# A change to a kernel

A Trainium2 kernel in raw Bass. Each change is traced through the code before it is run; then its result is given, and at the end why.

## The inputs

From the reference program:

~~~python
kernel_name = 'mk_prb_d1_jaxref_r8_a6d265'
~~~

The reference program's inputs, by name, type and shape:

~~~text
L0_attn_x: float32 [16, 256, 128]
L0_attn_Wq: float32 [128, 128]
L0_attn_bq: float32 [128]
L0_attn_Wl: float32 [128, 32]
L0_attn_bl: float32 [32]
L0_attn_Wk: float32 [32, 128]
L0_attn_bk: float32 [128]
L0_attn_Wv: float32 [32, 128]
L0_attn_bv: float32 [128]
L0_attn_Wo: float32 [128, 128]
L0_attn_bo: float32 [128]
L0_ffn_Wq: float32 [128, 256]
L0_ffn_bq: float32 [256]
L0_ffn_bn_gamma: float32 [32]
L0_ffn_bn_beta: float32 [32]
L0_ffn_sub_key0: float32 [32, 16]
L0_ffn_sub_key1: float32 [32, 16]
L0_ffn_expert_down: float32 [128, 128]
L0_ffn_expert_up: float32 [128, 128]
~~~

## The kernel

This version passes the check below. Parts that the changes do not touch are left out, as marked.

~~~python
from contextlib import ExitStack
import numpy as np
import concourse.bass as bass
from concourse import mybir
F32 = mybir.dt.float32
BF16 = mybir.dt.bfloat16
ALU = mybir.AluOpType
ACT = mybir.ActivationFunctionType
AX = mybir.AxisListType.X
P = 128
NEG = -1.0e20
C_ID, C_AVG, C_GRP = 0, 128, 256
# ... lines 13 to 22 left out
def program(nc, x, Wq, bq, Wl, bl, Wk, bk, Wv, bv, Wo, bo,
            fWq, fbq, gamma, beta, key0, key1, down, up, const, scratch, out):
    B, S, D = x.shape
    T = B * S
    NT = T // P
    CH = 512
    NC = T // CH
    TC = CH // P
    BT = S // P
    L = Wl.shape[1]
    H, DH = 16, 8
    NPAIR = H // 2
    SCALE = float(DH) ** -0.5
    VC = DH + 1
    VT = 2 * H * VC
    FH, FQ = 8, 32
    G = 2 * FH
    NK = 32
    TOP = 4
    KP = NK + TOP
    E = down.shape[0]
    TERMS = 6
    ROWS = TERMS * DH
# ... lines 46 to 48 left out
    RING = 4
    LAG = 11
# ... lines 51 to 54 left out
    with ctx:
# ... lines 56 to 60 left out
        ident = cst[:, C_ID:C_ID + P]
        ident_b = ident.bitcast(BF16).rearrange("p (n a) -> p n a", a=2)[:, :, 1]
# ... lines 63 to 66 left out
        wo_sb = sb("wo_sb", [P, D])
# ... lines 68 to 70 left out
        vecs = sb("vecs", [P, 10])
# ... lines 72 to 75 left out
        kblk = sb("kblk", [P, 8, NK])
        x_sb = sb("x_sb", [P, NT, D])
        xnT = sb("xnT", [P, T])
        gT = xnT
        st6 = sb("st6", [P, NT, 6]); mv = sb("mv", [P, NT, 2])
        ve = sb("ve", [P, NT]); sd = sb("sd", [P, NT]); rs = sb('rs', [P, NT])
        nm = ve
        eps = sb("eps", [P, 1])
        vhat = sb("vhat", [P, VC + NT * VT])
# ... lines 85 to 87 left out
        fqT = sb("fqT", [P, 2, T])
        rn_t = sb("rn_t", [P, CH]); rn = sb("rn", [P, NT, G])
        QS = sb("QS", [P, RING, NPAIR, S], BF16)
        KS = sb("KS", [P, RING, NPAIR, S], BF16)
        negm = sb("negm", [P, 2, BT, 2, NPAIR])
        mpart = sb("mpart", [P, BT, 2, 2, NPAIR], BF16)
        mT = sb("mT", [2 * H, S], BF16)
        Eb = sb("Eb", [P, 4, 2 * BT * S])
        xn_sb = Eb[:, 0, :].rearrange("p (a t d) -> p a t d", a=2, t=TC)
        sq = [Eb[:, 1 - i, :].rearrange("p (r n) -> p r n", r=2) for i in range(2)]
        q32 = Eb[:, 2, :].rearrange("p (r n) -> p r n", r=2)
        r32 = Eb[:, 3, :].rearrange("p (r n) -> p r n", r=2)
        Osb = sb("Osb", [P, 2, S])
        rden = sb("rden", [P, BT * H]); on = sb("on", [P, BT, D]); onT = sb("onT", [P, S])
        ysb = sb("ysb", [P, 2, BT, D])
        NH = BT * FH
        s_sb = sb("s_sb", [P, NH, 2, KP]); r_sb = sb("r_sb", [P, NH, KP])
        top8 = sb("top8", [P, NH, 2, 8]); top4 = sb("top4", [P, NH, 8])
        ZW = NK + 3 * TOP
        z_sb = sb("z_sb", [P, NH, ZW])
        den = sb("den", [P, NH, 2]); dinv = sb("dinv", [P, NH, 2])
        cmp = sb("cmp", [P, NH, TOP, TOP]); cm2 = sb("cm2", [P, NH, TOP, 2])
        ties = sb("ties", [P, NH, 6]); rank = sb("rank", [P, 4, NH, TOP])
        p0 = sb("p0", [P, NH, TOP]); p0s = sb("p0s", [P, NH, 2]); p0r = sb("p0r", [P, 3, NH])
# ... lines 112 to 117 stand in the diff
        psO, psM = bank[0][:, :], bank[1][:, :]
        psX = [psO, SI[1][:, 512:1024]]
        psQ, psK, psV = SJ[:, 0:512], SJ[:, 512:1024], SI[1][:, 0:512]
        psW = psQ
# ... lines 122 to 130 stand in the diff
            "ba bb bc bd bn dve_step "
            "ff sq n2 n2c n2r n2s rnT rn g g_ev "
            "si mx mh ms mt mt_ev mrow "
            "sj ex pv o_ev ct rd on onp onT "
            "fs fs_ev t8 t4 mr z ze es fd fe "
            "cmp c2 tie rk sel p0 ps p1 p2 dd fa rest "
            "pr last_pr wt wg y fin st0 st1 xb").split()
        s = {n: sem("s_" + n) for n in names}
        s_x = [sem(f"s_x{c}") for c in range(NC)]
        s_load = [sem(f"s_load{i}") for i in range(RING)]
        VSPLIT = 5
# ... lines 142 to 148 stand in the diff
            return col(v).unsqueeze(0).to_broadcast([4, FQ, 1])
        W0LOADS = [(cst[:, :], const), (wl_sb[:, :], Wl), (wkv_in[:, 0, :], Wk), (wkv_in[:, 1, :], Wv),
                   (vecs[0:L, 6:7], col(bl))]
        WLOADS = [(fwq_sb[:, :], fWq), (wq_sb[:, :], Wq), (vecs[:, 0:1], col(bq)), (vecs[:, 1:2], col(bk)),
                  (vecs[:, 7:8], col(bv)), (vecs[:, 4:5], col(fbq[0:P])), (vecs[:, 5:6], col(fbq[P:2 * P]))]
        W2LOADS = [(vecs[:, 2:3], four(gamma)), (vecs[:, 3:4], four(beta)),
                   (wo_sb[:, :], Wo), (down_sb[:, :], down), (up_sb[:, :], up),
                   (keys[:, 0, :], key0), (keys[:, 1, :], key1),
                   (bo_sb[:, :], bo.rearrange("(a n) -> a n", a=1).to_broadcast([P, D]))]
        NW0, NW, NW2 = (16 * len(w) for w in (W0LOADS, WLOADS, W2LOADS))
        NSPILL = 2 * PARTS
        NLOAD = 2 * sum(len(runs) for runs in RUNS)
        @block.sync
        def _(sp):
            for c in range(NC):
                sp.dma_start(x_sb[:, TC * c:TC * (c + 1), :], xt[:, TC * c:TC * (c + 1), :]).then_inc(s_x[c], 16)
                if c == 0:
                    for dst, src in W0LOADS:
                        sp.dma_start(dst, src).then_inc(s["w0"], 16)
                if c == 1:
                    for dst, src in WLOADS:
                        sp.dma_start(dst, src).then_inc(s["w"], 16)
            for dst, src in W2LOADS:
                sp.dma_start(dst, src).then_inc(s["w2"], 16)
            for e in range(2):
                r0 = 64 * e + ROWS
                ones = KS[r0:r0 + 2, :, :, :].rearrange("p a r n -> p (a r n)").bitcast(F32)
                sp.dma_start(ones.rearrange("p (a n) -> p a n", n=32),
                             const[0:2, C_ONE:C_END].unsqueeze(1).to_broadcast([2, RING * NPAIR * S // 64, 32])).then_inc(s["kone"], 16)
# ... lines 178 to 186 left out
            def load(b, e):
# ... lines 188 to 191 left out
                for t, dst in ((0, QS[:, b % RING]), (1, KS[:, b % RING])):
                    for term, part, length in RUNS[t]:
                        r0 = 64 * e + DH * term
                        src = scratch[t, c, NPAIR * e:NPAIR * (e + 1), part:part + length].rearrange("r a d n -> (a d) r n")
# ... lines 196 to 219 left out
        def _(act):
            A = nc.scalar.activation
            def first_part(c, t):
                nm = "qk"[t]
# ... lines 224 to 227 left out
            def second_part(c, t):
                nm = "qk"[t]
# ... lines 230 to 279 left out
            for slot in range(NSLOT):
                k = slot % 8
                if FILTER <= slot < FILTER + NC:
# ... lines 283 to 288 left out
                    A(sq[c % 2], fqT[:, :, c * CH:(c + 1) * CH], ACT.Square,
                      bias=bnv[:, 8:9], scale=bnv[:, 7:8]).then_inc(s["sq"], 1)
# ... lines 291 to 313 left out
                if k == 7 and 0 <= ba < B:
                    act.wait_ge(s["onp"], ba + 1)
                    if ba >= 1:
                        act.wait_ge(s["y"], ba)
                    A(onT[:, :], psM[:, 0:S], ACT.Identity, bias=vecs[:, 9:10]).then_inc(s["onT"], 1)
                by = (slot - LAG - 13) // 8
                if k == 0 and 0 <= by < B:
                    act.wait_ge(s["y"], by + 1)
                    if by >= 2:
                        act.wait_ge(s[f"st{by % 2}"], 16 * (by // 2))
                    A(ysb[:, by % 2, :, :].rearrange("p t d -> p (t d)"), psM[:, 0:S], ACT.Copy).then_inc(s["fin"], 1)
                n = slot - LAG
                if 0 <= n < NPAIR * B:
                    act.wait_ge(s["sj"], n + 1)
                    if n >= 4:
                        act.wait_ge(s["pv"], (n - 4) // 2 + 1)
                    elif n == 0:
# ... lines 331 to 333 left out
                    A(Eb[:, n % 4, :], SJ[:, :], ACT.Exp).then_inc(s["ex"], 1)
                if k == 0 and 0 <= b < B:
                    act.wait_ge(s["mt"], b + 1)
                    if b >= 1:
                        act.wait_ge(s["mrow"], 32 * b)
                    A(mT[:, :], psM[0:2 * H, 0:S], ACT.Copy).then_inc(s["mt_ev"], 1)
                if k == 6 and slot < NPAIR * B:
                    fb = fqT[:, :, slot // 8 * S:(slot // 8 + 1) * S]
                    A(fb, fb, ACT.Identity, bias=bnv[:, 8:9], scale=bnv[:, 7:8]).then_inc(s["ff"], 1)
                if slot == FILTER + NC:
                    act.wait_ge(s["n2r"], NC // 2)
                    A(rn_t[:, :], rn_t[:, :], ACT.Sqrt).then_inc(s["n2s"], 1)
# ... lines 346 to 351 stand in the diff
            turn = nc.tensor.transpose
            def project_qk(c):
                xc = xnT[:, c * CH:(c + 1) * CH]
                pe.wait_ge(s["xnT"], c + 1)
                if c >= 1:
                    pe.wait_ge(s["q_ev"], c)
                mm(psQ, wq_sb[:, :], xc, start=True, stop=True).then_inc(s["q"], 1)
                if c >= 1:
                    pe.wait_ge(s["k_ev"], c)
                mm(psK, wkv[:, 0, :], xc, start=True, stop=True).then_inc(s["k"], 1)
            def project_f(c):
                for r in range(2):
# ... lines 364 to 366 left out
                    mm(psF[i % 3], fwq_sb[:, r * P:(r + 1) * P], xnT[:, c * CH:(c + 1) * CH],
                       start=True, stop=True).then_inc(s["f"], 1)
            def project_v(c):
                xc = xnT[:, c * CH:(c + 1) * CH]
                if c >= 1:
                    pe.wait_ge(s["v_ev"], c)
                for t in range(TC):
                    last = mm(psV[:, t * P:(t + 1) * P], xc[:, t * P:(t + 1) * P], wkv[:, 1, :], start=True, stop=True)
                last.then_inc(s["v"], 1)
            def turn_x(c):
                pe.wait_ge(s["xn"], c + 1)
                if c >= 2:
                    pe.wait_ge(s["xnT"], c - 1)
                for t in range(TC):
                    last = turn(psX[c % 2][:, t * P:(t + 1) * P], xn_sb[:, c % 2, t, :], ident)
                last.then_inc(s["xT"], 1)
            pe.wait_ge(s["w0"], NW0)
# ... lines 384 to 407 left out
            pe.wait_ge(s["xnT"], NC)
# ... lines 409 to 412 left out
            pe.wait_ge(s["w2"], NW2)
            mm(psX[1][:, 0:E], down_sb[:, :], ident, start=True, stop=True).then_inc(s["dT"], 1)
            def si(n):
                b, pr = n // NPAIR, n % NPAIR
                if pr == 0:
                    pe.wait_ge(s_load[b % RING], 16 * NLOAD * (b // RING + 1))
                if n == 0:
                    pe.wait_ge(s["f_ev"], 2 * NC)
                elif n == 1:
                    pe.wait_ge(s["v_ev"], NC)
                    pe.wait_ge(s["downT"], 1)
                else:
                    pe.wait_ge(s["mx"], n - 1)
                for t in range(BT):
                    for e in range(2):
                        r = slice(64 * e, 64 * e + ROWS)
                        last = mm(SI[n % 2][:, (e * BT + t) * S:(e * BT + t + 1) * S],
                                  QS[r, b % RING, pr, t * P:(t + 1) * P], KS[r, b % RING, pr, :], start=True, stop=True)
                last.then_inc(s["si"], 1)
            def norms(c):
                pe.wait_ge(s["sq"], c + 1)
                if c >= 2 and c % 2 == 0:
                    pe.wait_ge(s["n2c"], c // 2)
                for r in range(2):
                    at = C_GRP + 120 - G * (c % 2) - 8 * r
                    for j in range(TC):
                        last = mm(psN[32 * j:32 * j + 32, (c // 2) * P:(c // 2 + 1) * P], cst[:, at:at + 32],
# ... lines 440 to 445 stand in the diff
                if slot == 0:
                    bn_variance()
                if slot == FILTER + NC + 1:
                    pe.wait_ge(s["n2s"], 1)
                    for t in range(NC // 2):
# ... lines 451 to 492 stand in the diff
                    norms(slot - FILTER)
                c = slot
                if c < NC:
                    if c >= 2:
                        pe.wait_ge(s["g_ev"], c - 1)
                    else:
                        pe.wait_ge(s["q_ev"], NC)
                        pe.wait_ge(s["k_ev"], NC)
                        pe.wait_ge(s["downT"], 1)
                    mm(psG[c % 2], downT[:, :], xnT[:, c * CH:(c + 1) * CH], start=True, stop=True).then_inc(s["g"], 1)
                if slot == 3:
                    pe.wait_ge(s["krep"], 1)
                    mm(psM[:, 0:NK], keys_rep[:, :, :, :].rearrange("k h a d -> k (h a d)"), cst[0:NK, 0:NK],
# ... lines 506 to 572 stand in the diff
            step = [0]
            V.memset(eps[:, :], LN_EPS).then_inc(s["eps"], 1)
            V.memset(vhat[:, VC + VSPLIT * TC * VT:], 0.0).then_inc(s["vzero2"], 1)
            dve.wait_ge(s["vzero2"], 1)
            V.memset(v_tiles(VSPLIT, NC)[:, :, DH:VC], 1.0).then_inc(s["vone"], 1)
            def chain(i):
                step[0] += 1
                i.then_inc(s["dve_step"], 1)
                dve.wait_ge(s["dve_step"], step[0])
            def q_ev(c):
                dve.wait_ge(s["q"], c + 1)
                if c == 0:
                    dve.wait_ge(s["w"], NW)
# ... lines 586 to 588 left out
                V.tensor_scalar(q32[:, 0, :], psQ, vecs[:, 0:1], SCALE, ALU.add, ALU.mult).then_inc(s["q_ev"], 1)
            def k_ev(c):
# ... lines 591 to 594 left out
                V.tensor_scalar(q32[:, 1, :], psK, vecs[:, 8:9], None, ALU.add).then_inc(s["k_ev"], 1)
            def v_rows(c):
                dve.wait_ge(s["v"], c + 1)
                if c == 0:
                    dve.wait_ge(s["vone"], 2)
                V.tensor_copy(v_tiles(c, c + 1)[:, :, 0:DH], psV.rearrange("p (n v) -> p n v", v=DH)).then_inc(s["v_ev"], 1)
# ... lines 601 to 618 left out
                V.tensor_copy(xnT[:, c * CH:(c + 1) * CH], psX[c % 2]).then_inc(s["xnT"], 1)
# ... lines 620 to 679 left out
            for slot in range(NSLOT):
                k = slot % 8
                b = slot // 8 - 1
                if slot < NPAIR * B:
                    bb, pr = slot // NPAIR, slot % NPAIR
# ... lines 685 to 687 left out
                    V.tensor_reduce(negm[:, bb % 2, :, :, pr].rearrange("p t e -> p e t"),
                                    SI[slot % 2][:, :].rearrange("p (e t j) -> p e t j", e=2, j=S),
                                    axis=AX, op=ALU.max, negate=True).then_inc(s["mx"], 1)
# ... lines 691 to 696 left out
                    V.tensor_tensor(wgT[:, :], psM[:, 0:S], gT[:, b * S:(b + 1) * S], ALU.mult).then_inc(s["wg"], 1)
                b = (slot - LAG - 10) // 8
                if k == 5 and 0 <= b < B:
                    dve.wait_ge(s["ct"], b + 1)
                    ct = psM.rearrange("p (c r) -> p c r", r=32)[:, :, 0:2 * VC].rearrange("p c (u v) -> p c u v", u=2)
# ... lines 702 to 715 left out
                if slot == FILTER + NC + 1:
# ... lines 717 to 720 left out
                    last.then_inc(s["rn"], 1)
                if k in (2, 3) and 0 <= b < B:
                    t = k - 2
                    dve.wait_ge(s["fs_ev"], 2 * b + t + 1)
                    if b >= 1:
                        dve.wait_ge(s["sel"], b)
                        dve.wait_ge(s["t4"], 2 * b)
                    for h in range(FH * t, FH * (t + 1)):
                        for a in range(2):
                            last = V.max(top8[:, h, a, :], s_sb[:, h, a, 0:NK])
                    last.then_inc(s["t8"], 1)
                if k == 6 and 0 <= b < B:
                    dve.wait_ge(s["ze"], b + 1)
                    if b >= 1:
                        dve.wait_ge(s["fa"], b)
                        dve.wait_ge(s["rest"], b)
                    V.tensor_reduce(den[:, :, :], z_sb[:, :, NK + TOP:ZW].rearrange("p h (a k) -> p h a k", a=2),
                                    axis=AX, op=ALU.add).then_inc(s["fd"], 1)
                    dve.wait_ge(s["fd"], b + 1)
                    V.reciprocal(dinv[:, :, :], den[:, :, :]).then_inc(s["fe"], 1)
                if k in (4, 5, 6, 7) and 0 <= b < B:
                    quarter = k - 4
                    t = quarter // 2
                    dve.wait_ge(s["t4"], 2 * b + t + 1)
                    if b >= 1:
                        dve.wait_ge(s["pr"], 4 * b - 2 * (1 - t))
                    for h in range(NH // 4 * quarter, NH // 4 * (quarter + 1)):
                        last = V.match_replace(r_sb[:, h, :], top4[:, h, :], s_sb[:, h, 1, :], NEG)
                    last.then_inc(s["mr"], 1)
                b = slot // 8 - 2
                if k == 0 and 0 <= b < B:
                    dve.wait_ge(s["ze"], b + 1)
# ... lines 753 to 769 stand in the diff
            TT = V.tensor_tensor
            V.memset(vhat[:, 0:VC + VSPLIT * TC * VT], 0.0).then_inc(s["vzero"], 1)
            pool.wait_ge(s["vzero"], 1)
            V.memset(v_tiles(0, VSPLIT)[:, :, DH:VC], 1.0).then_inc(s["vone"], 1)
            V.memset(s_sb[:, :, :, NK:KP], NEG)
            V.memset(top4[:, :, TOP:8], NEG).then_inc(s["pad"], 1)
            def residues(c):
                for t, nm in enumerate(("q", "k")):
                    pool.wait_ge(s["hi_" + nm], c + 1)
                    if c >= 1:
                        pool.wait_ge(s["lo_" + nm], c)
                        pool.wait_ge(s["mid_" + nm], c)
                    TT(r32[:, t, :], q32[:, t, :], parts[:, c % 2, t, 0, :], ALU.subtract).then_inc(s["r_" + nm], 1)
                pool.wait_ge(s["mid_q"], c + 1)
                TT(parts[:, c % 2, 0, 2, :], r32[:, 0, :], parts[:, c % 2, 0, 1, :], ALU.subtract).then_inc(s["lo_q"], 1)
                pool.wait_ge(s["mid_k"], c + 1)
                TT(parts[:, c % 2, 1, 2, :], r32[:, 1, :], parts[:, c % 2, 1, 1, :], ALU.subtract).then_inc(s["lo_k"], 1)
            for c in range(NC):
                residues(c)
                if c == 2:
                    pool.wait_ge(s["w2"], NW2)
                    TT(keys_sq[:, :, :], keys[:, :, :], keys[:, :, :], ALU.mult).then_inc(s["kn1"], 1)
# ... lines 792 to 794 left out
                if c == 6:
                    pool.wait_ge(s["kn5"], 1)
                    for h in range(4):
                        last = TT(keys_rep[:, h, :, :], keys[:, :, :],
                                  keys_n[:, :, 0:1].to_broadcast([NK, 2, 16]), ALU.mult)
                    last.then_inc(s["krep"], 1)
            for slot in range(NSLOT):
# ... lines 802 to 809 left out
                if k in (2, 3) and 0 <= b < B:
                    t = k - 2
                    hs = slice(FH * t, FH * (t + 1))
# ... lines 813 to 815 left out
                    V.tensor_copy(top4[:, hs, 0:TOP], top8[:, hs, 1, 0:TOP]).then_inc(s["t4"], 1)
                if k == 3 and 0 <= b < B:
# ... lines 818 to 824 left out
                    rb = rn[:, BT * b:BT * (b + 1), :].rearrange("p t (h a) -> p (t h) a", a=2)
# ... lines 826 to 831 left out
                    first = s_sb[:, :, 0, 0:TOP]
                    best = top8[:, :, 0, 0:TOP]
# ... lines 834 to 839 left out
                    V.tensor_scalar(cmp[:, :, :, :], cmp[:, :, :, :], 0.0, None, ALU.is_gt).then_inc(s["cmp"], 1)
                    pool.wait_ge(s["tie"], 2 * b + 1)
                    V.tensor_scalar(ties[:, :, :], ties[:, :, :], 0.0, None, ALU.is_equal).then_inc(s["tie"], 1)
# ... lines 843 to 845 left out
                    TT(rank[:, 0, :, :], cm2[:, :, :, 0], cm2[:, :, :, 1], ALU.add).then_inc(s["rk"], 1)
                    pool.wait_ge(s["tie"], 2 * b + 2)
                    for i, (lo, n, at) in enumerate(((1, 3, 0), (2, 2, 3), (3, 1, 5))):
                        pool.wait_ge(s["rk"], 4 * b + i + 1)
                        TT(rank[:, 0, :, lo:TOP], rank[:, 0, :, lo:TOP], ties[:, :, at:at + n], ALU.add).then_inc(s["rk"], 1)
                    pool.wait_ge(s["rk"], 4 * b + 4)
                    V.tensor_scalar(rank[:, 1, :, :], rank[:, 0, :, :], float(TOP), None, ALU.is_lt).then_inc(s["sel"], 1)
                if k == 6 and 0 <= b < B:
                    pool.wait_ge(s["ze"], b + 1)
                    pool.wait_ge(s["sel"], b + 1)
                    TT(p0[:, :, :], rank[:, 1, :, :], z_sb[:, :, NK:NK + TOP], ALU.mult).then_inc(s["p0"], 1)
                    pool.wait_ge(s["p0"], b + 1)
                    TT(p0s[:, :, :], p0[:, :, 0:2], p0[:, :, 2:4], ALU.add).then_inc(s["ps"], 1)
                    pool.wait_ge(s["ps"], b + 1)
                    TT(p0r[:, 0, :], p0s[:, :, 0], p0s[:, :, 1], ALU.add).then_inc(s["p1"], 1)
                    pool.wait_ge(s["fe"], b + 1)
                    TT(dd[:, :], dinv[:, :, 0], dinv[:, :, 1], ALU.mult).then_inc(s["dd"], 1)
                    pool.wait_ge(s["p1"], b + 1)
                    TT(p0r[:, 1, :], den[:, :, 0], p0r[:, 0, :], ALU.subtract).then_inc(s["p2"], 1)
                    pool.wait_ge(s["dd"], b + 1)
                    TT(a0[:, :, :], p0[:, :, :], dd[:, :].unsqueeze(2).to_broadcast([P, NH, TOP]), ALU.mult)\
                        .then_inc(s["fa"], 1)
                    pool.wait_ge(s["p2"], b + 1)
                    TT(p0r[:, 2, :], p0r[:, 1, :], dinv[:, :, 0], ALU.mult).then_inc(s["rest"], 1)
                bm = slot // 8
                if k == 7 and bm < B:
                    pool.wait_ge(s["mx"], NPAIR * (bm + 1))
                    if bm >= 1:
                        pool.wait_ge(s["mt"], bm)
                    most = negm[:, bm % 2, :, :, :]
                    V.tensor_copy(mpart[:, :, :, 0, :], most).then_inc(s["mh"], 1)
# ... lines 877 to 883 stand in the diff
                    if b >= 1:
                        pool.wait_ge(s["wt"], 2 * b - 1 + t)
                    hs = slice(FH * t, FH * (t + 1))
                    TT(prod[:, t, :, :, :], r_sb[:, hs, 0:NK].unsqueeze(2).to_broadcast([P, FH, TOP, NK]),
                       a0[:, hs, :].unsqueeze(3).to_broadcast([P, FH, TOP, NK]), ALU.mult).then_inc(s["pr"], 1)
                    pool.wait_ge(s["pr"], 4 * b + 2 * t + 1)
# ... lines 890 to 895 stand in the diff
BY_HEAD = ("L0_attn_Wq", "L0_attn_bq", "L0_attn_Wk", "L0_attn_bk")
def head_order(a):
    return a.reshape(-1, 2, 2, 2, 2, 8).transpose(0, 3, 1, 4, 2, 5).reshape(a.shape)
def kernel(**inputs):
    import concourse.bacc as bacc
    from concourse.bass_utils import run_bass_kernel_spmd
    nc = bacc.Bacc("TRN2", target_bir_lowering=False, num_devices=1)
    arrays, args = {}, []
    for name in NAMES:
        a = np.asarray(inputs[name])
        a = np.ascontiguousarray(head_order(a) if name in BY_HEAD else a)
        arrays[name] = a
# ... lines 908 to 915 left out
~~~

## The check

Each version is built for the chip and then run in the instruction-level simulator with its race detector on. The run must end, and the outputs must be finite and agree with the reference within bounds. A version can fail by a data race, a semaphore race, a deadlock, NaN or inf, wrong values, a read of memory that it has not written, or a refusal by the build. The simulator fills memory that was never written with NaN and refuses most reads of bytes that still belong to an earlier tile.

## Change 1, to the kernel above

~~~diff
--- before.py
+++ after.py
@@ -112,6 +112,8 @@
         dd = sb("dd", [P, NH]); a0 = sb("a0", [P, NH, TOP])
         prod = sb("prod", [P, BT, FH, TOP, NK])
         wgT = sb("wgT", [P, S])
+        s_last = fqT[:, 0, 0:NH * 2 * KP].rearrange("p (h a k) -> p h a k", a=2, k=KP)
+        wgT_last = fqT[:, 1, 0:S]
         SI = [ctx.enter_context(nc.psum_tensor(f"SI{i}", [P, 1024], F32)) for i in range(2)]
         SJ = ctx.enter_context(nc.psum_tensor("SJ", [P, 1024], F32))
         bank = [ctx.enter_context(nc.psum_tensor(f"bank{i}", [P, 512], F32)) for i in range(2)]
@@ -122,9 +124,12 @@
         psF = [SI[0][:, 0:512], SI[0][:, 512:1024], psM]
         psN = psO
         psG = [SJ[:, 0:512], SJ[:, 512:1024]]
+        psS = [SI[0][:, 0:512], SI[0][:, 512:1024]]
+        psT, psC, psP = SI[0][:, 0:S], SI[1][:, 0:512], SI[0][:, 512:512 + S]
+        psY = SJ[:, :].rearrange("p (t z) -> p t z", t=2)[:, :, 0:D]
         FILTER = 2
         names = (
-            "w0 w w2 eps stats aggr std rstd nm xn xT xnT vzero vzero2 vone kone pad "
+            "w0 w w2 eps stats aggr std rstd nm xn xT xnT vzero vzero2 vone kone pad pad2 "
             "wl wl_ev wkv wkv_ev q q_ev k k_ev v v_ev f f_ev f_st "
             "hi_q hi_k r_q r_k mid_q mid_k lo_q lo_k spill0 spill1 "
             "kn1 kn2 kn3 kn4 kn5 krep kmm kblk dT downT "
@@ -142,7 +147,11 @@
         def v_tiles(c0, c1):
             return vhat[:, VC + c0 * TC * VT:VC + c1 * TC * VT].rearrange("p (n v) -> p n v", v=2 * VC)
         block = ctx.enter_context(nc.Block())
-        NSLOT = NPAIR * B + LAG + 6
+        NSLOT = NPAIR * B
+        N0 = NSLOT - LAG
+        LB = B - 1
+        def second(n):
+            return SJ if n <= N0 else (SJ, SI[1], SI[0])[(n - N0) % 3]
         def col(v):
             return v.rearrange("(p a) -> p a", a=1)
         def four(v):
@@ -346,6 +355,53 @@
                 if k == 5 and 0 <= b < B:
                     act.wait_ge(s["z"], b + 1)
                     A(z_sb[:, :, :], z_sb[:, :, :], ACT.Exp).then_inc(s["ze"], 1)
+            def weights(n):
+                act.wait_ge(s["sj"], n + 1)
+                act.wait_ge(s["pv"], (n - 4) // 2 + 1)
+                A(Eb[:, n % 4, :], second(n)[:, :], ACT.Exp).then_inc(s["ex"], 1)
+            def last_scores(t):
+                act.wait_ge(s["fs"], 2 * LB + t + 1)
+                A(s_last[:, FH * t:FH * (t + 1), :, 0:NK].rearrange("p h a k -> p (h a) k"),
+                  psS[t].rearrange("p (g k) -> p g k", k=NK), ACT.Copy).then_inc(s["fs_ev"], 1)
+            def outputs(q):
+                act.wait_ge(s["pv"], 2 * q + 2)
+                act.wait_ge(s["ct"], q // 2)
+                A(Osb[:, q % 2, :], psO[:, (q % 2) * S:(q % 2 + 1) * S], ACT.Copy).then_inc(s["o_ev"], 1)
+            def heads_turned(b, src):
+                act.wait_ge(s["onp"], b + 1)
+                act.wait_ge(s["y"], b)
+                A(onT[:, :], src, ACT.Identity, bias=vecs[:, 9:10]).then_inc(s["onT"], 1)
+            def finished(b, src):
+                act.wait_ge(s["y"], b + 1)
+                act.wait_ge(s[f"st{b % 2}"], 16 * (b // 2))
+                A(ysb[:, b % 2, :, :], src, ACT.Copy).then_inc(s["fin"], 1)
+            in_bank = psM[:, 0:S].rearrange("p (t d) -> p t d", d=D)
+            finished(LB - 2, in_bank)
+            act.wait_ge(s["pad2"], 1)
+            last_scores(0)
+            weights(N0)
+            act.wait_ge(s["mt"], B)
+            act.wait_ge(s["mrow"], 32 * LB)
+            A(mT[:, :], psM[0:2 * H, 0:S], ACT.Copy).then_inc(s["mt_ev"], 1)
+            last_scores(1)
+            weights(N0 + 1)
+            outputs(2 * LB - 2)
+            for n in range(N0 + 2, N0 + 5):
+                weights(n)
+            outputs(2 * LB - 1)
+            weights(N0 + 5)
+            act.wait_ge(s["z"], B)
+            A(z_sb[:, :, :], z_sb[:, :, :], ACT.Exp).then_inc(s["ze"], 1)
+            for n in range(N0 + 6, N0 + 9):
+                weights(n)
+            outputs(2 * LB)
+            weights(N0 + 9)
+            heads_turned(LB - 1, psM[:, 0:S])
+            weights(N0 + 10)
+            finished(LB - 1, in_bank)
+            outputs(2 * LB + 1)
+            heads_turned(LB, psP)
+            finished(LB, psY)
         @block.tensor
         def _(pe):
             mm = nc.tensor.matmul
@@ -440,6 +496,84 @@
                                   sq[c % 2][:, r, j * P:(j + 1) * P], start=(c % 2 + r == 0), stop=(c % 2 + r == 2),
                                   tile_position=(0, 32 * j), skip_group_check=True)
                 last.then_inc(s["n2"], 1)
+            def sj(n):
+                b, pr = n // NPAIR, n % NPAIR
+                if pr == 0:
+                    pe.wait_ge(s["mrow"], 32 * (b + 1))
+                if n == 0:
+                    pe.wait_ge(s["kone"], 32)
+                    pe.wait_ge(s["g_ev"], NC)
+                elif n <= N0:
+                    pe.wait_ge(s["ex"], n)
+                elif n == N0 + 1:
+                    pe.wait_ge(s["mx"], NSLOT)
+                elif n == N0 + 2:
+                    pe.wait_ge(s["fs_ev"], 2 * B)
+                else:
+                    pe.wait_ge(s["ex"], n - 2)
+                for t in range(BT):
+                    for e in range(2):
+                        r = slice(64 * e, 64 * e + ROWS + 2)
+                        last = mm(second(n)[:, (e * BT + t) * S:(e * BT + t + 1) * S],
+                                  KS[r, b % RING, pr, t * P:(t + 1) * P],
+                                  QS[r, b % RING, pr, :], start=True, stop=True)
+                last.then_inc(s["sj"], 1)
+            def values(g):
+                b = g // 4
+                pe.wait_ge(s["ex"], 2 * g + 2)
+                q, u = g // 2, g % 2
+                if g == 0:
+                    pe.wait_ge(s["rn"], 1)
+                    pe.wait_ge(s["v_ev"], NC)
+                elif q >= 2 and u == 0:
+                    pe.wait_ge(s["o_ev"], q - 1)
+                for t in range(BT):
+                    for c in range(4):
+                        h = 8 * (q % 2) + 2 * c + u
+                        v0 = VC + (BT * b + t) * VT + 2 * VC * h - VC * u
+                        e0 = ((c % 2) * BT + t) * S
+                        last = mm(psO[32 * c:32 * c + 2 * VC, (q % 2) * S:(q % 2 + 1) * S], vhat[:, v0:v0 + 2 * VC],
+                                  Eb[:, (2 * g + c // 2) % 4, e0:e0 + S], start=(u + t == 0), stop=(u + t == BT),
+                                  tile_position=(0, 32 * c), skip_group_check=True)
+                last.then_inc(s["pv"], 1)
+            def turn_maxima(b):
+                pe.wait_ge(s["ms"], b + 1)
+                if b >= 2:
+                    pe.wait_ge(s["fin"], b - 1)
+                for t in range(BT):
+                    last = mm(psM[0:2 * H, t * P:(t + 1) * P], mpart[:, t, :, :, :].rearrange("p e a r -> p (e a r)"),
+                              ident_b, start=True, stop=True)
+                last.then_inc(s["mt"], 1)
+            def scores(b, t, dst):
+                tok = (BT * b + t) * P
+                for r in range(2):
+                    last = mm(dst[:, 256 * r:256 * (r + 1)], fqT[:, r, tok:tok + P],
+                              kblk[:, :, :].rearrange("p g k -> p (g k)"), start=True, stop=True)
+                last.then_inc(s["fs"], 1)
+            def turn_products(t, dst):
+                for h in range(FH):
+                    last = mm(dst[:, t * P:(t + 1) * P], prod[:, t, h, :, :].rearrange("p i j -> p (i j)"), ident,
+                              start=(h == 0), stop=(h == FH - 1), is_transpose=True)
+                last.then_inc(s["wt"], 1)
+            def turn_outputs(b, dst):
+                pe.wait_ge(s["o_ev"], 2 * (b + 1))
+                pe.wait_ge(s["wg"], b + 1)
+                for t in range(BT):
+                    for q in range(2):
+                        last = turn(dst[:, (2 * t + q) * P:(2 * t + q + 1) * P], Osb[:, q, t * P:(t + 1) * P], ident)
+                last.then_inc(s["ct"], 1)
+            def turn_heads(b, dst):
+                pe.wait_ge(s["on"], b + 1)
+                for t in range(BT):
+                    last = turn(dst[:, t * P:(t + 1) * P], on[:, t, :], ident)
+                last.then_inc(s["onp"], 1)
+            def finish(b):
+                pe.wait_ge(s["onT"], b + 1)
+                for t in range(BT):
+                    mm(psM[:, t * D:(t + 1) * D], onT[:, t * P:(t + 1) * P], wo_sb[:, :], start=True, stop=False)
+                    mm(psM[:, t * D:(t + 1) * D], wgT[:, t * P:(t + 1) * P], up_sb[:, :], start=False, stop=False)
+                    last = mm(psM[:, t * D:(t + 1) * D], ident, x_sb[:, BT * b + t, :], start=False, stop=True)
+                last.then_inc(s["y"], 1)
             si(0)
             for slot in range(NSLOT):
                 k = slot % 8
@@ -451,42 +585,11 @@
                         last = turn(psN[:, t * P:(t + 1) * P], rn_t[:, t * P:(t + 1) * P], ident)
                     last.then_inc(s["rnT"], 1)
                 n = slot - LAG
-                if 0 <= n < NPAIR * B:
-                    b, pr = n // NPAIR, n % NPAIR
-                    if pr == 0:
-                        pe.wait_ge(s["mrow"], 32 * (b + 1))
-                    if n >= 1:
-                        pe.wait_ge(s["ex"], n)
-                    else:
-                        pe.wait_ge(s["kone"], 32)
-                        pe.wait_ge(s["g_ev"], NC)
-                    for t in range(BT):
-                        for e in range(2):
-                            r = slice(64 * e, 64 * e + ROWS + 2)
-                            last = mm(SJ[:, (e * BT + t) * S:(e * BT + t + 1) * S],
-                                      KS[r, b % RING, pr, t * P:(t + 1) * P],
-                                      QS[r, b % RING, pr, :], start=True, stop=True)
-                    last.then_inc(s["sj"], 1)
+                if n >= 0:
+                    sj(n)
                 m = slot - LAG - 3
-                if m >= 0 and m % 2 == 0 and m // 2 < 4 * B:
-                    g = m // 2
-                    b = g // 4
-                    pe.wait_ge(s["ex"], 2 * g + 2)
-                    q, u = g // 2, g % 2
-                    if g == 0:
-                        pe.wait_ge(s["rn"], 1)
-                        pe.wait_ge(s["v_ev"], NC)
-                    elif q >= 2 and u == 0:
-                        pe.wait_ge(s["o_ev"], q - 1)
-                    for t in range(BT):
-                        for c in range(4):
-                            h = 8 * (q % 2) + 2 * c + u
-                            v0 = VC + (BT * b + t) * VT + 2 * VC * h - VC * u
-                            e0 = ((c % 2) * BT + t) * S
-                            last = mm(psO[32 * c:32 * c + 2 * VC, (q % 2) * S:(q % 2 + 1) * S], vhat[:, v0:v0 + 2 * VC],
-                                      Eb[:, (2 * g + c // 2) % 4, e0:e0 + S], start=(u + t == 0), stop=(u + t == BT),
-                                      tile_position=(0, 32 * c), skip_group_check=True)
-                    last.then_inc(s["pv"], 1)
+                if m >= 0 and m % 2 == 0:
+                    values(m // 2)
                 if slot < NPAIR * B - 1:
                     si(slot + 1)
                 if FILTER <= slot < FILTER + NC:
@@ -506,67 +609,79 @@
                        start=True, stop=True).then_inc(s["kmm"], 1)
                 b = slot // 8 - 1
                 if k == 0 and 0 <= b < B:
-                    pe.wait_ge(s["ms"], b + 1)
-                    if b >= 2:
-                        pe.wait_ge(s["fin"], b - 1)
-                    for t in range(BT):
-                        last = mm(psM[0:2 * H, t * P:(t + 1) * P], mpart[:, t, :, :, :].rearrange("p e a r -> p (e a r)"),
-                                  ident_b, start=True, stop=True)
-                    last.then_inc(s["mt"], 1)
+                    turn_maxima(b)
                 if k in (1, 2) and 0 <= b < B:
-                    t = k - 1
-                    if b == 0 and t == 0:
+                    if b == 0 and k == 1:
                         pe.wait_ge(s["kblk"], 1)
-                    if t == 0:
+                    if k == 1:
                         pe.wait_ge(s["mt_ev"], b + 1)
                         pe.wait_ge(s["ff"], b + 1)
                     else:
                         pe.wait_ge(s["fs_ev"], 2 * b + 1)
-                    tok = (BT * b + t) * P
-                    for r in range(2):
-                        last = mm(psM[:, 256 * r:256 * (r + 1)], fqT[:, r, tok:tok + P],
-                                  kblk[:, :, :].rearrange("p g k -> p (g k)"), start=True, stop=True)
-                    last.then_inc(s["fs"], 1)
+                    scores(b, k - 1, psM)
                 b = (slot - LAG - 8) // 8
                 if k in (3, 4) and 0 <= b < B:
                     t = k - 3
-                    if b < B - 1 or t == 0:
-                        pe.wait_ge(s["pr"], 4 * b + 2 * t + 2)
-                    else:
-                        pe.wait_ge(s["last_pr"], 2)
+                    pe.wait_ge(s["pr"], 4 * b + 2 * t + 2)
                     if t == 0:
-                        if b + 1 < B:
-                            pe.wait_ge(s["fs_ev"], 2 * (b + 2))
-                        else:
-                            pe.wait_ge(s["fin"], b)
-                    for h in range(FH):
-                        last = mm(psM[:, t * P:(t + 1) * P], prod[:, t, h, :, :].rearrange("p i j -> p (i j)"), ident,
-                                  start=(h == 0), stop=(h == FH - 1), is_transpose=True)
-                    last.then_inc(s["wt"], 1)
+                        pe.wait_ge(s["fs_ev"], 2 * (b + 2))
+                    turn_products(t, psM)
                 b = (slot - LAG - 10) // 8
                 if k == 5 and 0 <= b < B:
-                    pe.wait_ge(s["o_ev"], 2 * (b + 1))
-                    pe.wait_ge(s["wg"], b + 1)
-                    for t in range(BT):
-                        for q in range(2):
-                            last = turn(psM[:, (2 * t + q) * P:(2 * t + q + 1) * P], Osb[:, q, t * P:(t + 1) * P], ident)
-                    last.then_inc(s["ct"], 1)
+                    turn_outputs(b, psM)
                 b = (slot - LAG - 11) // 8
                 if k == 6 and 0 <= b < B:
-                    pe.wait_ge(s["on"], b + 1)
-                    for t in range(BT):
-                        last = turn(psM[:, t * P:(t + 1) * P], on[:, t, :], ident)
-                    last.then_inc(s["onp"], 1)
+                    turn_heads(b, psM)
                 b = (slot - LAG - 12) // 8
                 if k == 7 and 0 <= b < B:
-                    pe.wait_ge(s["onT"], b + 1)
                     if b == 0:
                         pe.wait_ge(s["xb"], 4)
-                    for t in range(BT):
-                        mm(psM[:, t * D:(t + 1) * D], onT[:, t * P:(t + 1) * P], wo_sb[:, :], start=True, stop=False)
-                        mm(psM[:, t * D:(t + 1) * D], wgT[:, t * P:(t + 1) * P], up_sb[:, :], start=False, stop=False)
-                        last = mm(psM[:, t * D:(t + 1) * D], ident, x_sb[:, BT * b + t, :], start=False, stop=True)
-                    last.then_inc(s["y"], 1)
+                    finish(b)
+            pe.wait_ge(s["mx"], NSLOT - 1)
+            pe.wait_ge(s["ff"], B)
+            for t in range(BT):
+                scores(LB, t, psS[t])
+            sj(N0)
+            turn_maxima(LB)
+            values(4 * LB - 3)
+            sj(N0 + 1)
+            sj(N0 + 2)
+            values(4 * LB - 2)
+            pe.wait_ge(s["mt_ev"], B)
+            pe.wait_ge(s["pr"], 4 * LB - 2)
+            turn_products(0, psM)
+            sj(N0 + 3)
+            sj(N0 + 4)
+            sj(N0 + 5)
+            values(4 * LB - 1)
+            pe.wait_ge(s["pr"], 4 * LB)
+            turn_products(1, psM)
+            sj(N0 + 6)
+            turn_outputs(LB - 1, psM)
+            values(4 * LB)
+            sj(N0 + 7)
+            sj(N0 + 8)
+            values(4 * LB + 1)
+            sj(N0 + 9)
+            turn_heads(LB - 1, psM)
+            sj(N0 + 10)
+            values(4 * LB + 2)
+            finish(LB - 1)
+            pe.wait_ge(s["ex"], N0 + 9)
+            pe.wait_ge(s["last_pr"], 2)
+            turn_products(0, psT)
+            values(4 * LB + 3)
+            pe.wait_ge(s["last_pr"], 4)
+            turn_products(1, psT)
+            turn_outputs(LB, psC)
+            for t in range(BT):
+                mm(psY[:, t, :], wgT_last[:, t * P:(t + 1) * P], up_sb[:, :], start=True, stop=False)
+                mm(psY[:, t, :], ident, x_sb[:, BT * LB + t, :], start=False, stop=False)
+            turn_heads(LB, psP)
+            pe.wait_ge(s["onT"], B)
+            for t in range(BT):
+                last = mm(psY[:, t, :], onT[:, t * P:(t + 1) * P], wo_sb[:, :], start=False, stop=True)
+            last.then_inc(s["y"], 1)
         @block.vector
         def _(dve):
             V = nc.vector
@@ -753,17 +868,83 @@
                     dve.wait_ge(s["mr"], 4 * b + 4)
                     V.scalar_tensor_tensor(r_sb[:, :, 0:NK], r_sb[:, :, 0:NK], NEG, z_sb[:, :, 0:NK],
                                            ALU.is_equal, ALU.mult).then_inc(s["es"], 1)
-                if k == 1 and b == B - 1:
-                    dve.wait_ge(s["fa"], B)
-                    dve.wait_ge(s["es"], B)
-                    dve.wait_ge(s["wt"], 2 * b)
-                    V.tensor_tensor(prod[:, 1, :, :, :], r_sb[:, FH:NH, 0:NK].unsqueeze(2).to_broadcast([P, FH, TOP, NK]),
-                                    a0[:, FH:NH, :].unsqueeze(3).to_broadcast([P, FH, TOP, NK]), ALU.mult)\
-                        .then_inc(s["last_pr"], 1)
-                    dve.wait_ge(s["last_pr"], 1)
-                    dve.wait_ge(s["rest"], B)
-                    lastx = prod[:, 1, :, TOP - 1, NK - 1]
-                    V.tensor_tensor(lastx, lastx, p0r[:, 2, FH:NH], ALU.add).then_inc(s["last_pr"], 1)
+            def gated(b, src, dst):
+                dve.wait_ge(s["wt"], 2 * (b + 1))
+                V.tensor_tensor(dst[:, :], src, gT[:, b * S:(b + 1) * S], ALU.mult).then_inc(s["wg"], 1)
+            def normalised(b, src):
+                dve.wait_ge(s["ct"], b + 1)
+                ct = src.rearrange("p (c r) -> p c r", r=32)[:, :, 0:2 * VC].rearrange("p c (u v) -> p c u v", u=2)
+                dve.wait_ge(s["onp"], b)
+                V.reciprocal(rden[:, :].rearrange("p (c u) -> p c u", u=2), ct[:, :, :, DH]).then_inc(s["rd"], 1)
+                dve.wait_ge(s["rd"], b + 1)
+                V.tensor_tensor(on[:, :, :].rearrange("p t (c u v) -> p (t c) u v", u=2, v=DH), ct[:, :, :, 0:DH],
+                                rden[:, :].rearrange("p (c u) -> p c u", u=2).unsqueeze(3).to_broadcast([P, BT * H // 2, 2, DH]),
+                                ALU.mult).then_inc(s["on"], 1)
+            def second_half(b):
+                dve.wait_ge(s["ze"], b + 1)
+                dve.wait_ge(s["mr"], 4 * b + 4)
+                V.scalar_tensor_tensor(r_sb[:, :, 0:NK], r_sb[:, :, 0:NK], NEG, z_sb[:, :, 0:NK],
+                                       ALU.is_equal, ALU.mult).then_inc(s["es"], 1)
+            second_half(LB - 1)
+            dve.wait_ge(s["sel"], LB)
+            dve.wait_ge(s["t4"], 2 * LB)
+            for t in range(2):
+                dve.wait_ge(s["fs_ev"], 2 * LB + t + 1)
+                for h in range(FH * t, FH * (t + 1)):
+                    for a in range(2):
+                        last = V.max(top8[:, h, a, :], s_last[:, h, a, 0:NK])
+                last.then_inc(s["t8"], 1)
+            for t in range(2):
+                dve.wait_ge(s["t4"], 2 * LB + t + 1)
+                dve.wait_ge(s["pr"], 4 * LB - 2 * (1 - t))
+                for h in range(FH * t, FH * (t + 1)):
+                    last = V.match_replace(r_sb[:, h, :], top4[:, h, :], s_last[:, h, 1, :], NEG)
+                last.then_inc(s["mr"], 2)
+            dve.wait_ge(s["y"], LB - 1)
+            gated(LB - 1, psM[:, 0:S], wgT)
+            first = s_last[:, :, 0, 0:TOP]
+            best = top8[:, :, 0, 0:TOP]
+            dve.wait_ge(s["t8"], 2 * B)
+            V.tensor_tensor(cmp[:, :, :, :], best.unsqueeze(2).to_broadcast([P, NH, TOP, TOP]),
+                            first.unsqueeze(3).to_broadcast([P, NH, TOP, TOP]), ALU.subtract).then_inc(s["cmp"], 1)
+            V.tensor_tensor(ties[:, :, 0:3], first[:, :, 1:4], first[:, :, 0:3], ALU.subtract)
+            V.tensor_tensor(ties[:, :, 3:5], first[:, :, 2:4], first[:, :, 0:2], ALU.subtract)
+            V.tensor_tensor(ties[:, :, 5:6], first[:, :, 3:4], first[:, :, 0:1], ALU.subtract).then_inc(s["tie"], 1)
+            dve.wait_ge(s["cmp"], 2 * LB + 1)
+            V.tensor_scalar(cmp[:, :, :, :], cmp[:, :, :, :], 0.0, None, ALU.is_gt).then_inc(s["cmp"], 1)
+            dve.wait_ge(s["tie"], 2 * LB + 1)
+            V.tensor_scalar(ties[:, :, :], ties[:, :, :], 0.0, None, ALU.is_equal).then_inc(s["tie"], 1)
+            dve.wait_ge(s["cmp"], 2 * LB + 2)
+            V.tensor_tensor(cm2[:, :, :, :], cmp[:, :, :, 0:2], cmp[:, :, :, 2:4], ALU.add).then_inc(s["c2"], 1)
+            dve.wait_ge(s["c2"], LB + 1)
+            V.tensor_tensor(rank[:, 0, :, :], cm2[:, :, :, 0], cm2[:, :, :, 1], ALU.add).then_inc(s["rk"], 1)
+            dve.wait_ge(s["tie"], 2 * LB + 2)
+            for i, (lo, n, at) in enumerate(((1, 3, 0), (2, 2, 3), (3, 1, 5))):
+                dve.wait_ge(s["rk"], 4 * LB + i + 1)
+                V.tensor_tensor(rank[:, 0, :, lo:TOP], rank[:, 0, :, lo:TOP], ties[:, :, at:at + n], ALU.add).then_inc(s["rk"], 1)
+            dve.wait_ge(s["rk"], 4 * LB + 4)
+            V.tensor_scalar(rank[:, 1, :, :], rank[:, 0, :, :], float(TOP), None, ALU.is_lt).then_inc(s["sel"], 1)
+            second_half(LB)
+            dve.wait_ge(s["fa"], LB)
+            dve.wait_ge(s["rest"], LB)
+            V.tensor_reduce(den[:, :, :], z_sb[:, :, NK + TOP:ZW].rearrange("p h (a k) -> p h a k", a=2),
+                            axis=AX, op=ALU.add).then_inc(s["fd"], 1)
+            dve.wait_ge(s["fd"], B)
+            V.reciprocal(dinv[:, :, :], den[:, :, :]).then_inc(s["fe"], 1)
+            normalised(LB - 1, psM)
+            dve.wait_ge(s["fa"], B)
+            dve.wait_ge(s["es"], B)
+            dve.wait_ge(s["wt"], 2 * LB)
+            for t in range(2):
+                hs = slice(FH * t, FH * (t + 1))
+                V.tensor_tensor(prod[:, t, :, :, :], r_sb[:, hs, 0:NK].unsqueeze(2).to_broadcast([P, FH, TOP, NK]),
+                                a0[:, hs, :].unsqueeze(3).to_broadcast([P, FH, TOP, NK]), ALU.mult).then_inc(s["last_pr"], 1)
+                dve.wait_ge(s["last_pr"], 2 * t + 1)
+                dve.wait_ge(s["rest"], B)
+                lastx = prod[:, t, :, TOP - 1, NK - 1]
+                V.tensor_tensor(lastx, lastx, p0r[:, 2, hs], ALU.add).then_inc(s["last_pr"], 1)
+            gated(LB, psT, wgT_last)
+            normalised(LB, psC)
         @block.gpsimd
         def _(pool):
             V = nc.gpsimd
@@ -877,7 +1058,7 @@
                     pool.wait_ge(s["mh"], bm + 1)
                     TT(mpart[:, :, :, 1, :], most, mpart[:, :, :, 0, :], ALU.subtract).then_inc(s["ms"], 1)
                 b = slot // 8 - 2
-                if k in (0, 1) and 0 <= b < B and not (b == B - 1 and k == 1):
+                if k in (0, 1) and 0 <= b < B:
                     t = k
                     pool.wait_ge(s["fa"], b + 1)
                     pool.wait_ge(s["es"], b + 1)
@@ -890,6 +1071,50 @@
                     pool.wait_ge(s["rest"], b + 1)
                     lastx = prod[:, t, :, TOP - 1, NK - 1]
                     TT(lastx, lastx, p0r[:, 2, hs], ALU.add).then_inc(s["pr"], 1)
+                if slot == 68:
+                    pool.wait_ge(s["fs"], 10)
+                    V.memset(s_last[:, :, :, NK:KP], NEG).then_inc(s["pad2"], 1)
+            b = LB
+            for t in range(2):
+                hs = slice(FH * t, FH * (t + 1))
+                if t == 0:
+                    pool.wait_ge(s["fa"], b)
+                    pool.wait_ge(s["es"], b)
+                pool.wait_ge(s["wt"], 2 * b - 3 + t)
+                TT(prod[:, t, :, :, :], r_sb[:, hs, 0:NK].unsqueeze(2).to_broadcast([P, FH, TOP, NK]),
+                   a0[:, hs, :].unsqueeze(3).to_broadcast([P, FH, TOP, NK]), ALU.mult).then_inc(s["pr"], 1)
+                pool.wait_ge(s["pr"], 4 * b - 3 + 2 * t)
+                pool.wait_ge(s["rest"], b)
+                lastx = prod[:, t, :, TOP - 1, NK - 1]
+                TT(lastx, lastx, p0r[:, 2, hs], ALU.add).then_inc(s["pr"], 1)
+                pool.wait_ge(s["t8"], 2 * b + t + 1)
+                pool.wait_ge(s["mr"], 4 * b)
+                V.tensor_copy(top4[:, hs, 0:TOP], top8[:, hs, 1, 0:TOP]).then_inc(s["t4"], 1)
+            pool.wait_ge(s["fs_ev"], 2 * b + 2)
+            pool.wait_ge(s["fd"], b)
+            pool.wait_ge(s["p0"], b)
+            rb = rn[:, BT * b:BT * (b + 1), :].rearrange("p t (h a) -> p (t h) a", a=2)
+            def each(a, n):
+                return rb[:, :, a:a + 1].to_broadcast([P, NH, n])
+            TT(z_sb[:, :, NK:NK + TOP], s_last[:, :, 0, 0:TOP], each(0, TOP), ALU.mult)
+            TT(z_sb[:, :, NK + TOP:NK + 2 * TOP], top8[:, :, 0, 0:TOP], each(0, TOP), ALU.mult)
+            TT(z_sb[:, :, NK + 2 * TOP:ZW], top8[:, :, 1, 0:TOP], each(1, TOP), ALU.mult)
+            TT(z_sb[:, :, 0:NK], s_last[:, :, 1, 0:NK], each(1, NK), ALU.mult).then_inc(s["z"], 1)
+            pool.wait_ge(s["ze"], b + 1)
+            pool.wait_ge(s["sel"], b + 1)
+            TT(p0[:, :, :], rank[:, 1, :, :], z_sb[:, :, NK:NK + TOP], ALU.mult).then_inc(s["p0"], 1)
+            pool.wait_ge(s["p0"], b + 1)
+            TT(p0s[:, :, :], p0[:, :, 0:2], p0[:, :, 2:4], ALU.add).then_inc(s["ps"], 1)
+            pool.wait_ge(s["ps"], b + 1)
+            TT(p0r[:, 0, :], p0s[:, :, 0], p0s[:, :, 1], ALU.add).then_inc(s["p1"], 1)
+            pool.wait_ge(s["fe"], b + 1)
+            TT(dd[:, :], dinv[:, :, 0], dinv[:, :, 1], ALU.mult).then_inc(s["dd"], 1)
+            pool.wait_ge(s["p1"], b + 1)
+            TT(p0r[:, 1, :], den[:, :, 0], p0r[:, 0, :], ALU.subtract).then_inc(s["p2"], 1)
+            pool.wait_ge(s["dd"], b + 1)
+            TT(a0[:, :, :], p0[:, :, :], dd[:, :].unsqueeze(2).to_broadcast([P, NH, TOP]), ALU.mult).then_inc(s["fa"], 1)
+            pool.wait_ge(s["p2"], b + 1)
+            TT(p0r[:, 2, :], p0r[:, 1, :], dinv[:, :, 0], ALU.mult).then_inc(s["rest"], 1)
 NAMES = ["L0_attn_x", "L0_attn_Wq", "L0_attn_bq", "L0_attn_Wl", "L0_attn_bl", "L0_attn_Wk", "L0_attn_bk",
          "L0_attn_Wv", "L0_attn_bv", "L0_attn_Wo", "L0_attn_bo", "L0_ffn_Wq", "L0_ffn_bq", "L0_ffn_bn_gamma",
          "L0_ffn_bn_beta", "L0_ffn_sub_key0", "L0_ffn_sub_key1", "L0_ffn_expert_down", "L0_ffn_expert_up"]
~~~

### Trace

1. Hunks in order.
 - Two views over `fqT`: `s_last` (half 0, `NH*2*KP` columns) and `wgT_last` (half 1, 256 columns).
 - PSUM views `psS`, `psT`, `psC`, `psP`, `psY` over SI0, SI1, SJ. New semaphore `pad2`.
 - `NSLOT = NPAIR*B`, `N0`, `LB`, `second(n)`.
 - ACT tail. PE helpers, shortened PE loop, PE tail.
 - DVE: the in-loop last product goes, a tail comes (ranking, gating, normalising).
 - Pool: the `k == 1` exclusion goes, a `pad2` memset at slot 68 and a tail come.

2. Sizes. `Eb` against `SJ` gives 2·BT·S = 1024, so S=256, BT=2. `rn_t` has 512 columns and `NC // 2` transposes of 128, so NC=8, T=4096, B=16. NSLOT=128, N0=117, LB=15, NH=16, KP=36. Slot 68 exists.

3. What the loop still does. `sj` runs n=0..116. `values` runs g=0..56 (slot 126, m=112). `si(127)` is issued at slot 126. Products, outputs turned, heads and finish reach b=13 at slots 123/124, 125, 126, 127. Scores and maxima reach b=14. DVE `mr` is 60, `es` 14 (slot 120, b=13), `fd` 15; Pool has `pr` 56 and `ms` 16. ACT's `fin` is 13 (slot 120, by=12). The tails start at n=117, g=57, b=14 products, and `finished(13)`; each joins without gap. The in-loop `o_ev` lines are left out; the tail needs q=0..27 there.

4. Are the bytes under `s_last` still wanted? Columns 0..1151 of half 0 belong to batches 0..4 (1280 tokens). Pool waits `fs >= 10`, which is scores of b=0..4. Scores of b wait `ff >= b+1`, and the in-place `ff` follows the `sq` reads on ACT. `last_scores` waits `pad2` and writes 0:NK, the memset writes NK:KP, so every byte that `match_replace` reads is written. `wgT_last` is batch 0, half 1, long consumed. The aliasing is ordered.

5. SI0 and SI1 at the turn. `scores` into SI0 wait `mx >= 127`, the reduction of si(126). `sj(118)` into SI1 waits `mx >= 128`. `sj(119)` into SI0 waits `fs_ev >= 32`. Rotation: 120 SJ, 121 SI1, 122 SI0, 123 SJ, 124 SI1, 125 SI0, 126 SJ, 127 SI1. For n=120 the wait is `ex >= 118`, the exp of 117, the former SJ user; for 127 it is 125, the exp of 124. Both are exact.

6. Does `Eb` get overwritten early? `weights(117)` waits pv 57, covering n=113; 118 waits 58, covering 114; 122 waits 60, covering 118; 127 waits 62, covering 123. Correct at each end.

7. Deadlock walk over ACT and PE.
 - ACT: `finished(13)` needs y 14, given at slot 127. PE `turn_maxima(15)` needs fin 14. `sj(119)` needs both `last_scores`, which need sj 118, mt 16 and mrow 480, all earlier in PE order or from older batches.
 - `values(58)` needs ex 118. `sj(122)` needs ex 120; before it ACT runs `outputs(28)` on pv 58 and ct 14.
 - `turn_outputs(14)` needs o_ev 30: `outputs(29)` waits pv 60, already issued as `values(59)`.
 - `values(61)` needs ex 124, behind ACT's wait for z 16.

8. Can z 16 arrive? Pool: es 15 (DVE's first tail op), product t=0, then t8 31 (needs fs_ev 31), t4 31, product t=1 to pr 60, t8 32, t4 32, then z. DVE issues both `t8` halves before waiting t4, then waits pr 58 and 60. Product t=1 needs only wt 28. No cycle.

9. Late part. `turn_heads(14)` needs on 15; DVE passes ze 16 first, which ACT gives before weights(123). `finish(14)` needs onT 15, after `weights(126)`, whose sj was issued. `turn_products(0, psT)` needs ex 126 (SI0's last exp, n=125) and last_pr 2. `outputs(31)` needs pv 64 and y 15. `turn_outputs(15)` needs o_ev 32 and wg 16, with wt 32 already issued. Then on 16, onp 16, onT 16, y 16. It ends.

10. psM. Maxima of b=15 are copied out before `mt_ev >= 16` lets products in; `gated(14)` reads after wt 30; `turn_outputs(14)` waits wg 15; `turn_heads(14)` waits on 15; `finish(14)` waits onT 15. Each handover has its wait.

11. Final accumulation. `psY` puts t=0 and t=1 in different SJ banks. The Trainium skill's PSUM page says `first_mm` clears the `has_written` bits of its whole bank on the quadrants it writes, so a start in another bank leaves an open group alone; between start and the `onT` matmul only `psP` in SI0 is written. SJ's last exp (n=126) is covered by ex 128. The three terms are those of `finish`.

12. `psO`: could `outputs(28)` read one half while `values(58)` writes the other? Yes. The wait `o_ev >= q - 1` covers only q-2, and bytes are disjoint. The PSUM page warns that different engines on one bank and quadrant collide at any address. The loop's own waits, unchanged, leave the same pair unordered, with repeated opportunity in a version that passes. That is evidence about the check, not proof of safety on silicon; it remains a risk.

13. Ranking moved to DVE. `cmp`, `tie`, `c2`, `rk`, `sel` had Pool increments; DVE first waits `sel >= 15`, the end of Pool's chain, so cmp 31, tie 31 and rk 61 can only be met by its own. `rank[:, 1]` was read by Pool's p0(14); DVE has waited pr 60, past fa 15. The first two `ties` ops carry no increment, but the third follows on VectorE's strict FIFO, and the reader waits on it.

14. `s["mr"], 2` twice brings 60 to 64, what `second_half(15)` waits for. Is an increment of 2 legal on an engine instruction? The Trainium skill's overview gives compute increments as 1. No printed compute instruction uses another value, so this stays a build risk.

15. Tail data of Pool and DVE. `z_sb` rewriting waits es 15, fd 15, p0 15. `den` waits fa 15 and rest 15. `prod` on DVE waits wt 30; `last_pr` 1 to 4 alternate correctly. `r_sb` rewriting waits pr 58 and 60. Three free dimensions on DVE match the removed `prod` op. Pool touches no PSUM.

16. Forecast. No certain fault appears. The riskiest new access is the write into `s_last` over `fqT`, closed by `pool.wait_ge(s["fs"], 10)` and `pad2`. The shared `psO` bank, the increment by 2 and unseen loop lines leave some doubt. Passing is expected.

Verdict before the run: it passes the check (chance of passing: 77 in 100).

### Result

The version failed with a data race.

~~~text
PsumBankConflict: PSUM bank conflict (core 0): PE WRITE(bank0) and the earlier Activation READ(bank0) both use PSUM bank 6, partitions 0-31, and nothing orders them: the earlier instruction is Activation instruction #367 and engine PE is only synchronized with Activation instructions through #365.
Prior Instruction I-1487 : ACT Activation wait:S[s_ct]>=14 out=[dt.float32@Osb_set:[[512, 128], [1, 256]]] in=[dt.float32@bank0_set:[[512, 128], [1, 256]], 0, 1, 0] func=ActivationFunctionType.Copy  update:S[s_o_ev]++1
Current Instruction I-4302 :  PE Matmult wait:S[s_o_ev]>=28 out=[dt.float32@bank0_set+256:[[512, 18], [1, 256]]] in=[dt.float32@Eb_set:[[4096, 128], [1, 256]], dt.float32@vhat_set+8217:[[9225, 128], [1, 18]]] start_tensor_calc=True stop_tensor_calc=False tile_size=(128, 32) tile_position=(0, 0) 
~~~

## Trying a fix

Step 12 found this pair: `outputs(28)` is Activation #367, and `values(58)` passed `o_ev >= 28` before writing `bank0+256` in bank 6. Its inference that the pair stays unordered as in the loop was wrong. The tail's `sj(119)` waits `fs_ev >= 32`, which reaches only #365. `values(62)` repeats the slip with `outputs(30)`: it needs 31, as `values(58)` needs 29.

~~~diff
--- before.py
+++ after.py
@@ -647,4 +647,5 @@
             sj(N0 + 1)
             sj(N0 + 2)
+            pe.wait_ge(s["o_ev"], 2 * LB - 1)
             values(4 * LB - 2)
             pe.wait_ge(s["mt_ev"], B)
@@ -666,4 +667,5 @@
             turn_heads(LB - 1, psM)
             sj(N0 + 10)
+            pe.wait_ge(s["o_ev"], 2 * LB + 1)
             values(4 * LB + 2)
             finish(LB - 1)
~~~

The counts 29 and 31 put both bank 6 writes after `outputs(28)` and `outputs(30)`. Those need `pv` 58 and 62 and `ct` 14 and 15, all given by earlier PE work, so no cycle arises. `values(60)` already follows `turn_outputs(14)` and its wait for `o_ev` 30. Recounting the other tail banks found each handover ordered. A later fault on a left-out line or in the VectorE and Pool tails remains possible, yet passing is likely. Chance of passing: 82 in 100.

The patched version passed the check.

The run confirms that the two waits together satisfy the check; neither hunk was tried alone, so the gap before `values(62)` rests on the code, and the patched version was not run on a chip. The patch cures the fault in program order. It gives up the overlap of `values(58)` with `outputs(28)` and of `values(62)` with `outputs(30)`. The rest of the change stays, and no further place shows in the printed lines.

## Why change 1 failed

The deciding rule is the PSUM page's in the Trainium skill: a TensorE write and a ScalarE read on one bank × quadrant collide even at disjoint columns. If the two overlap on a chip, the read can return wrong data with `PSUM_COLLISION` (not run).

Before the change the wait for `ex` in `sj`, one exp beyond what `values` asks for, likely protected the pair; ACT's loop line for the evacuation is left out.

The trace in hindsight. Step 12 went wrong. It named the right pair and the right rule and kept the risk on silicon, but expected the check to pass on the ground that "The loop's own waits, unchanged, leave the same pair unordered". Only the `o_ev` line was examined.

In the loop, `sj(n)` runs before `values(m // 2)` in the same slot. With m = n - 3 its `pe.wait_ge(s["ex"], n)` is 2g + 3, against the 2g + 2 that `values` asks for.

The old kernel ran `sj(119)` with `ex` >= 119 before `values(58)`. The change replaces that wait with `fs_ev` and puts `outputs(28)` after `weights(118)`. Tracing ACT's printed tail against PE's would have shown the gap.

Step 16's "No certain fault appears" rests on that inference and is false with it.

Step 14's build doubt was unfounded: the patched version keeps `s["mr"], 2`.

To carry over. When a tail gets rotating score buffers and looser waits, recheck every pair that shares a PSUM bank and quadrant, because a wait set for another buffer may have been ordering it. Before dismissing a pair as equally open in passing code, list all earlier waits on that engine.
